# A change to a kernel

A Trainium2 kernel in raw Bass. Each change is traced through the code before it is run; then its result is given, and at the end why.

## The inputs

From the reference program:

~~~python
kernel_name = 'mk_flamingo_gated_d2_seqx_r4_cd4c29'
~~~

The reference program's inputs, by name, type and shape:

~~~text
x: float32 [1, 2048, 256]
ctx_1024: float32 [1, 1601, 256]
g_xattn: float32 [2]
g_ffn: float32 [2]
L0_xattn_Wq: float32 [256, 256]
L0_xattn_bq: float32 [256]
L0_xattn_Wkv: float32 [256, 512]
L0_xattn_bkv: float32 [512]
L0_xattn_Wo: float32 [256, 256]
L0_xattn_bo: float32 [256]
L0_ffn_weight: float32 [256, 256]
L0_ffn_bias: float32 [256]
L1_xattn_w_q: float32 [256, 1024]
L1_xattn_w_k: float32 [256, 1024]
L1_xattn_w_v: float32 [256, 1024]
L1_xattn_w_o: float32 [1024, 256]
L1_ffn_router_w: float32 [8, 256]
L1_ffn_w1: float32 [8, 256, 512]
L1_ffn_w2: float32 [8, 512, 256]
~~~

## The kernel

This version passes the check below. Parts that the changes do not touch are left out, as marked.

~~~python
from contextlib import ExitStack
import concourse.bass as bass
from concourse import mybir
from concourse.alu_op_type import AluOpType as ALU
F32, F16, BF16, U32 = mybir.dt.float32, mybir.dt.float16, mybir.dt.bfloat16, mybir.dt.uint32
I32 = mybir.dt.int32
ACT = mybir.ActivationFunctionType
AX = mybir.AxisListType
T = 2048
E = 256
C = 1601
H = 16
P = 128
NT = T // P
NB = T // 512
KT = -(-C // P)
KLAST = C - (KT - 1) * P
KC = E // P
NEXP = 8
FF = 512
EPS = 1e-5
REL = C - T
# ... lines 23 to 41 left out
        self.iters = self.groups * NB
# ... lines 43 to 61 left out
def chunk_plan(L, block):
# ... lines 63 to 68 left out
    at = [L.chunks * d // done[-1] for d in done] + [L.chunks] * (2 * (L.units - L.chunk_units))
    return [range(a, b) for a, b in zip(at, at[1:])]
def flamingo_gated_two_layer_kernel(nc, x, ctx, g_xattn, g_ffn, wq0, bq0, wkv0, bkv0, wo0, bo0, fw, fb,
                                    wq1, wk1, wv1, wo1, router, w1, w2, key_rows, query_rows, out):
    L0 = Layer(0, 4, 16, 16 ** -0.5)
    L1 = Layer(1, 2, 64, 64 ** -0.5)
    es = ExitStack()
    with es:
        def sb(name, shape, dt):
            return es.enter_context(nc.sbuf_tensor(name, shape, dt))
        def sem(name):
            return es.enter_context(nc.semaphore(name))
        X = sb("X", [P, NT, E], F32)
        XT = sb("XT", [P, KC, T], F32)
        CT = sb("CT", [P, KC, C + 7], F32)
        KS = sb("KS", [P, 2, 4, KT * P], F16)
        QS = sb("QS", [P, 2, 4, T], F16)
        QM = sb("QM", [P, 2, 4, T], BF16)
        PB = sb("PB", [P, PR, 512], F32)
        WOG = sb("WOG", [P, 2, E], F32)
        TAB = sb("TAB", [P, 3, TABW], F16)
        OO = sb("OO", [P, 2, 512], F32)
        ACC = sb("ACC", [P, 2, 512], F32)
        IDF = sb("IDF", [P, P], F32)
        IDH = sb("IDH", [P, 10, P], F16)
        SEL = sb("SEL", [P, P], F32)
        ONES = sb("ONES", [P, P], F32)
        WQ = sb("WQ", [P, 2, KC, P], F32)
        WK = sb("WK", [P, 2, KC, P], F32)
        MX = sb("MX", [P, 4, 4, NCH], F32)
        MN = sb("MN", [P, 4, 4], F32)
        MS = sb("MS", [P, 4, P], F16)
# ... lines 101 to 112 left out
        ROWS = sb("ROWS", [1, 3 * E], F32)
        RT = sb("RT", [P, KC, NEXP], F32)
        TW = sb("TW", [P, 4, NT], F32)
        IOT = sb("IOT", [P, NEXP], F32)
        BANK = [es.enter_context(nc.psum_tensor(f"bank{i}", [P, 512], F32)) for i in range(8)]
        XTf = XT[:, :, :].rearrange("p k t -> p (k t)")
        VG = XTf[:, 0:KT * P].rearrange("p (t c) -> p t c", c=P)
        WIN = XTf[:, KT * P:KT * P + (WINW + 1) // 2].bitcast(F16)
        REC = XTf[:, 3400:3912]
        JUNK = [XTf[:, 2700 + 204 * i:2904 + 204 * i].bitcast(BF16) for i in range(3)]
        Y = PB[:, 0:8, :].rearrange("p a c -> p (a c)").rearrange("p (i e) -> p i e", e=E)
        VST = PB[:, 8:12, :].rearrange("p a c -> p (a c)").rearrange("p (s c) -> p s c", s=2)
        QMf = QM[:, :, :, :].rearrange("p a b c -> p (a b c)")
        CX = QMf.bitcast(F32)[:, 0:KT * E].rearrange("p (i e) -> p i e", e=E)
        STG = QMf.bitcast(F16).rearrange("p (s n c) -> p s n c", s=2, n=4)
        QZ = [QMf.bitcast(F32)[:, i * NT * E:(i + 1) * NT * E].rearrange("p (i e) -> p i e", e=E) for i in range(2)]
        STM = [OO[:, :, :].rearrange("p a c -> p (a c)").bitcast(BF16),
               ACC[:, :, :].rearrange("p a c -> p (a c)").bitcast(BF16)]
        KSf = KS[:, :, :, :].rearrange("p a b c -> p (a b c)").bitcast(F32)
        QSf = QS[:, :, :, :].rearrange("p a b c -> p (a b c)").bitcast(F32)
# ... lines 133 to 138 stand in the diff
        QSh = QSf[:, 4096:8192].bitcast(F16)
        HH, HL = ([QSh[:, (2 * n + i) * 2048:(2 * n + i + 1) * 2048].rearrange("p (f t) -> p f t", f=4) for i in range(2)]
                  for n in range(2))
        QMh = QMf.bitcast(F16)
        XH, XL = (QMh[:, n * KC * T:(n + 1) * KC * T].rearrange("p (k t) -> p k t", k=KC) for n in range(2))
        half = lambda i, n, m: QMh[:, 2 * KC * T + (4 * i + 2 * n + m) * 1024:2 * KC * T + (4 * i + 2 * n + m + 1) * 1024]
        W1H, W1L = ([half(i, 0, m).rearrange("p (k f) -> p k f", k=KC) for i in range(2)] for m in range(2))
        W2H, W2L = ([half(i, 1, m).rearrange("p (k f) -> p k f", k=4) for i in range(2)] for m in range(2))
        WV = QSf[:, 0:KC * 1024].rearrange("p (k f) -> p k f", k=KC)
        TABf = TAB[:, :, :].rearrange("p a c -> p (a c)").bitcast(F32)
        wide = lambda i: TABf[:, i * NT * NEXP:(i + 1) * NT * NEXP].rearrange("p (i e) -> p i e", e=NEXP)
# ... lines 150 to 152 left out
        GE = TABf[:, 7 * NT * NEXP:8 * NT * NEXP].rearrange("p (e i) -> p e i", i=NT)
        def scratch(name, shape, dt):
            return nc.dram_tensor(name, shape, dt, kind="Internal").ap()
        QH_D = [scratch("qh0", (E, T), F16), scratch("qh1", (1024, T), F16)]
        QL_D = [scratch("ql0", (E, T), F16), scratch("ql1", (1024, T), F16)]
        QM_D = scratch("qm0", (E, T), BF16)
        KH_D = [scratch("kh0", (E, C), F16), scratch("kh1", (1024, C), F16)]
        KL_D = [scratch("kl0", (E, C), F16), scratch("kl1", (1024, C), F16)]
# ... lines 161 to 164 left out
        EBANK = BANK[6:8]
# ... lines 166 to 181 left out
        tp_evac_v = [sem(f"tp_evac_v{i}") for i in range(5)]
        ctx_t = 4
        w_loaded = [[sem(f"w_loaded{l}{p}") for p in range(2)] for l in range(2)]
        wv_loaded = [sem("wv_loaded0"), sem("wv_loaded1")]
        pj_done = [sem("pj_done0"), sem("pj_done1")]
# ... lines 187 to 192 stand in the diff
        v_out = [[sem(f"v_out{l}{p}") for p in range(2)] for l in range(2)]
        cleared = sem("cleared")
        stack_ld = [sem("stack_ld0"), sem("stack_ld1")]
        vg_ld = [[sem(f"vg_ld{l}{i}") for i in range(len(PIECES))] for l in range(2)]
        scored = [sem("scored0"), sem("scored1")]
# ... lines 198 to 211 left out
        x_added = [sem("x_added0"), sem("x_added1")]
# ... lines 213 to 216 left out
        fwt_evac, ff_done, ff_added = sem("fwt_evac"), sem("ff_done"), sem("ff_added")
# ... lines 218 to 226 left out
        def ge(eng, s, n, per, off):
            if isinstance(n, int) and n * per + off <= 0:
                return
            eng.wait_ge(s, n * per + off)
        block = es.enter_context(nc.Block())
        @block.sync
        def _(sp):
            def load(dst, src, s):
                sp.dma_start(dst, src).then_inc(s, 16)
# ... lines 236 to 250 stand in the diff
                w = 512 if l == 0 else 1024
                sp.dma_start(V_D[l][n * P:n * P + kr, :], VST[0:kr, par, 0:w]).then_inc(v_out[l][par], 16)
            def load_stacks(l, g, par):
                L = (L0, L1)[l]
                s = stack_ld[l]
                if not isinstance(g, int) or g:
                    sp.wait_ge(s, L.loads * g)
                    sp.sem_inc(sp_passed, 1)
                r = bass.ds(g * 64 if l == 0 else g * P, 64 if l == 0 else P)
                if l == 0:
                    heads = lambda d: d[r, :].rearrange("(h d) c -> d h c", d=16)
                    load(KS[0:16, par, :, 0:C], heads(KH_D[0]), s)
                    load(KS[16:32, par, :, 0:C], heads(KL_D[0]), s)
                    load(KS[32:48, par, :, 0:C], heads(KH_D[0]), s)
                    load(QS[0:16, par, :, :], heads(QH_D[0]), s)
                    load(QS[16:32, par, :, :], heads(QH_D[0]), s)
                    load(QS[32:48, par, :, :], heads(QL_D[0]), s)
                    rows = slice(ROW0, ROW0 + NROWS)
                    load(KS[rows, par, :, 0:C], key_rows[bass.ds(g, 1)].rearrange("g r c -> r g c")
                         .broadcast_to([NROWS, 4, C]), s)
                    load(QS[rows, par, :, :], query_rows, s)
                    load(QM[0:16, par, :, :], heads(QM_D), s)
                    load(QM[16:32, par, :, :], heads(QM_D), s)
                else:
                    heads = lambda d: d[r, :].rearrange("(h d) c -> d h c", d=64)
                    load(KS[0:64, par, 0:4:2, 0:C], heads(KH_D[1]), s)
                    load(KS[64:128, par, 0:4:2, 0:C], heads(KL_D[1]), s)
                    load(KS[0:64, par, 1:4:2, 0:C], heads(KH_D[1]), s)
                    load(QS[0:64, par, 0:4:2, :], heads(QH_D[1]), s)
                    load(QS[64:128, par, 0:4:2, :], heads(QH_D[1]), s)
                    load(QS[0:64, par, 1:4:2, :], heads(QL_D[1]), s)
                if l == 0:
                    for h in range(4):
                        load(WOG[32 * h:32 * h + 16, par, :], wo0[bass.ds(g * 64 + 16 * h, 16), :], s)
                else:
                    load(WOG[:, par, :], wo1[bass.ds(g * P, P), :], s)
            def load_values(l, g):
                L = (L0, L1)[l]
                for i, (t0, t1) in enumerate(PIECES):
                    if not (isinstance(g, int) and g == 0):
                        sp.wait_ge(pv_done[l], (g * NB - 1) * L.units + t1 * L.group)
                        sp.sem_inc(sp_passed, 1)
                    if t1 < KT:
                        v = V_D[l][t0 * P:t1 * P, :].rearrange("(t p) n -> p t n", p=P)
                        load(VG[:, t0:t1, :], v[:, :, bass.ds(g * P, P)], vg_ld[l][i])
                    else:
# ... lines 297 to 305 stand in the diff
                    sp.sem_inc(sp_passed, 1)
                    load_stacks(l, g, par)
                with sp.Fori(1, L.groups // 2) as k:
                    for par in range(2):
# ... lines 310 to 316 stand in the diff
            for m in range(KC):
                store_slice(0, m, m, slice(m * P, (m + 1) * P))
                sp.wait_ge(qm_done, 4 * (m + 1))
                sp.dma_start(QM_D[m * P:(m + 1) * P, :], STM[m][:, :]).then_inc(st_out[0][m], 16)
            for par in range(2):
                sp.wait_ge(st_out[0][par], 80)
                sp.wait_ge(v_out[0][par], 16 * (7 - par))
            sp.wait_ge(cleared, 4)
            attention_loads(0)
            sp.wait_ge(pv_done[0], L0.iters * L0.units)
# ... lines 327 to 346 stand in the diff
            def expert(e, par):
                load(W1S[par], w1[e].rearrange("(k p) f -> p k f", p=P) if isinstance(e, int)
                     else w1[bass.ds(e, 1)].rearrange("o (k p) f -> p (o k) f", p=P), w1_ld[par])
                load(W2S[par], w2[e].rearrange("(k p) f -> p k f", p=P) if isinstance(e, int)
                     else w2[bass.ds(e, 1)].rearrange("o (k p) f -> p (o k) f", p=P), w1_ld[par])
            expert(0, 0)
            expert(1, 1)
            with sp.Fori(0, NEXP // 2 - 1) as k:
                for par in range(2):
                    sp.wait_ge(w_split, (2 * k + par + 1) * 4)
                    sp.sem_inc(sp_passed, 1)
                    expert(2 * k + par + 2, par)
            sp.wait_ge(mo_added, NEXP * 8)
            sp.dma_start(out[0].rearrange("(i p) e -> p i e", p=P), X[:, :, :]).then_inc(out_done, 16)
            sp.wait_ge(out_done, 16)
        @block.gpsimd
        def _(pool):
# ... lines 364 to 391 left out
            nc.gpsimd.memset(KSf[:, :], 0.0).then_inc(cleared, 1)
            pool.wait_ge(pv_proj[0], KT)
            nc.gpsimd.memset(QSf[:, :], 0.0).then_inc(cleared, 1)
            for par in range(2):
                pool.wait_ge(st_out[0][par], 80)
            nc.gpsimd.memset(QMf.bitcast(F32), 0.0).then_inc(cleared, 1)
            pool.wait_ge(cleared, 3)
            nc.gpsimd.memset(KS[64:65, :, :, :], 1.0).then_inc(cleared, 1)
            def window(nt):
                qb = nt % 4
                if not (isinstance(nt, int) and nt == 0):
                    pool.wait_ge(mx_reduced[0], nt * L0.chunks)
                at = (3 - qb) * 256 + (TAB0 - REL - 3 * P - 3 * 512) // 2
                nc.gpsimd.tensor_copy(WIN[:, :].bitcast(I32), TAB[:, 0, :].bitcast(I32)[:, bass.ds(at, (WINW + 1) // 2)]
                                      ).then_inc(win_ready, 1)
            pool.wait_ge(cleared, 4)
# ... lines 408 to 420 stand in the diff
                    for h in range(2):
                        u = 2 * t + h
                        pool.wait_ge(exp_done[1], L1.units * n + u + 1)
                        if t == 2:
                            pool.wait_ge(acc_begun, 2 * n + h + 1)
# ... lines 426 to 430 left out
            with pool.Fori(1, L1.iters) as n:
                sums(n)
            def split_weights(e, pair, par):
                pool.wait_ge(w1_ld[par], 32 * (pair + 1))
                ge(pool, mo_done, e, 8, -8)
# ... lines 436 to 444 left out
                for w, high, low in weights:
                    nc.gpsimd.tensor_tensor(out=low[par], in0=w[par], in1=high[par], op=ALU.subtract).then_inc(w_split, 1)
# ... lines 447 to 452 left out
        def _(act):
            def load(dst, src):
                act.dma_start(dst, src).then_inc(small_loaded, 16)
# ... lines 456 to 460 left out
            with nc.allow_non_contiguous_dma(reason="small"):
                load(BQ[:, :, 0], bq0.rearrange("(k p) -> p k", p=P))
                load(BK[:, :], bkv0[0:E].rearrange("(k p) -> p k", p=P))
                for k in range(KC):
                    load(RT[:, k, :], router.rearrange("e (k p) -> k p e", p=P)[k])
            act.wait_ge(small_loaded, SMALL)
            nc.scalar.activation(GATE[:, :], GRAW[:, :], ACT.Tanh).then_inc(gates, 1)
            def take_transposes(stage, dst, n, even):
                for j in range(n):
                    if (j % 2 == 0) == even:
                        act.wait_ge(tp_done[stage], j + 1)
                        d, w = dst(j)
                        nc.scalar.activation(d, BANK[j % 4][:, 0:w], ACT.Copy).then_inc(tp_evac_a[stage], 1)
            def ctx_dst(j):
                k, b = j & 1, j >> 1
                w = min(512, C - 512 * b)
                return CT[:, k, 512 * b:512 * b + w], w
            def xt_dst(j):
                k, b = j & 1, j >> 1
                return XT[:, k, 512 * b:512 * b + 512], 512
# ... lines 481 to 489 stand in the diff
                    for j in range(1 + l):
                        b = (1 + l) * n + j
                        act.wait_ge(pv_proj[l], b + 1)
                        src = BANK[b % 8][0:kr, 0:w]
                        if l == 0:
                            nc.scalar.activation(VST[0:kr, par, 0:512].rearrange("p (h c) -> p h c", c=32)[:, :, 0:16],
                                                 src.rearrange("p (h c) -> p h c", c=16), ACT.Copy).then_inc(v_evac[l], 1)
# ... lines 497 to 504 stand in the diff
                    if l == 0:
                        bias = BQ[:, m, 0:1] if j < 4 else BK[:, m:m + 1]
                        nc.scalar.activation(dst, BANK[j][:, 0:w], ACT.Identity, bias=bias).then_inc(hi_done[l], 1)
                        if j < 4:
# ... lines 509 to 515 stand in the diff
                    act.wait_ge(m_turned[l], nt + 1)
                slot = h if l == 0 else 2 * h + 1
                nc.scalar.activation(QS[64:65, par, slot, bass.ds(qb * 512, 512)],
                                     EBANK[1][32 * h:32 * h + 1, :], ACT.Copy).then_inc(m_row[l], 1)
            def attend(l, n, last):
                L = (L0, L1)[l]
                first = isinstance(n, int) and n == 0
                for u in range(L.units):
# ... lines 524 to 539 left out
                    if not last and L.turn_at < u <= L.turn_at + L.group:
                        m_row_of(l, n + 1, u - L.turn_at - 1)
            def take_output(l, e):
                act.wait_ge(pv_done[l], (L0, L1)[l].units * (e + 1))
                ge(act, on_done[l], e, 1, 0)
                nc.scalar.activation(OO[:, 0, :], OBANK[:, :], ACT.Copy).then_inc(osb_done[l], 1)
            def attention(l):
                L = (L0, L1)[l]
                for h in range(L.group):
                    m_row_of(l, 0, h)
                attend(l, 0, False)
                with act.Fori(1, L.iters - 1) as n:
                    attend(l, n, False)
                attend(l, L.iters - 1, True)
                take_output(l, L.iters - 1)
            take_transposes(ctx_t, ctx_dst, 8, True)
# ... lines 556 to 576 stand in the diff
            take_transposes(3, xt_dst, 8, True)
            act.wait_ge(tp_evac_a[3], 4)
            act.wait_ge(tp_evac_v[3], 4)
            for b in range(4):
                for k in range(KC):
                    at = slice(512 * b, 512 * b + 512)
                    nc.scalar.activation(XH[:, k, at], XT[:, k, at], ACT.Copy).then_inc(x_high, 1)
            act.wait_ge(e_in, 1)
            nc.scalar.activation(TW[:, 1, :], TW[:, 0, :], ACT.Exp).then_inc(e_out, 1)
            def gelus(e):
                for b in range(4):
                    for f in range(4):
                        i = 4 * b + f
                        act.wait_ge(h_mm, e * 16 + i + 1)
                        if f == 0:
                            ge(act, mo_done, e * 4 + b, 2, -2)
                        for dst in (HT, HH):
# ... lines 594 to 599 left out
        def _(dve):
# ... lines 601 to 605 left out
            def normalise(stage):
                for i in range(NT):
                    nc.vector.bn_stats(STAT[:, i, :], X[:, i, :]).then_inc(stats, 1)
                dve.wait_ge(stats, 32 * stage + NT)
                for i in range(NT):
                    nc.vector.bn_aggr(MV[:, i, :], STAT[:, i, :]).then_inc(stats, 1)
                dve.wait_ge(stats, 32 * stage + 2 * NT)
# ... lines 613 to 619 left out
                for i in range(NT):
                    nc.vector.tensor_scalar(Y[:, i, :], X[:, i, :], MV[:, i, 0:1], RS[:, i:i + 1],
                                            ALU.subtract, ALU.mult).then_inc(y_ready[stage], 1)
            def take_transposes(stage, n, dst):
                for j in range(1, n, 2):
                    dve.wait_ge(tp_done[stage], j + 1)
                    d, w = dst(j)
                    nc.vector.tensor_copy(d, BANK[j % 4][:, 0:w]).then_inc(tp_evac_v[stage], 1)
# ... lines 628 to 652 left out
            for m in range(9):
                nc.vector.tensor_scalar(IDH[:, m, :], IDF[:, :], 4.0 * 2.0 ** -m, None, ALU.mult)
            nc.vector.tensor_copy(IDH[:, 9, :], IDF[:, :]).then_inc(tables, 1)
            for h in range(H):
                nc.vector.memset(SLOPE4[:, h:h + 1], 4.0 * 2.0 ** (-(h + 1) / 2))
            d = KSf[:, 0:TABW]
# ... lines 659 to 662 left out
            link(nc.vector.tensor_scalar(a, d, ROOT_HALF, None, ALU.mult))
            link(nc.vector.tensor_copy(TAB[:, 1, :], a))
            nc.vector.tensor_tensor(TAB[:, 2, :], a, TAB[:, 1, :], ALU.subtract).then_inc(tables, 1)
            dve.wait_ge(small_loaded, SMALL)
            nc.vector.tensor_tensor(BQ[:, :, 1], BQ[:, :, 0], QSC[:, :], ALU.mult).then_inc(biases, 1)
            v = VST[:, :, 0:512].rearrange("p s (h c) -> p s h c", c=32)
# ... lines 669 to 676 stand in the diff
                    w = 512 if j < 4 else min(512, C - 512 * b)
                    at = slice(512 * b, 512 * b + w)
                    hi, lo = (STG[:, par, (0 if j < 4 else 2) + i, at] for i in range(2))
                    if l == 0:
                        nc.vector.scalar_tensor_tensor(out=lo, in0=BANK[j][:, 0:w],
# ... lines 682 to 688 stand in the diff
                k0, w = CHUNKS[ch]
                dve.wait_ge(mx_scored[l], L.chunks * nt + c + 1)
                src = MBANK[c % 3][:, 0:w]
                if l == 0:
                    if c == 0:
                        dve.wait_ge(win_ready, nt + 1)
                    dve.sem_inc(dve_passed, 1)
                    at = (3 - i) * P + k0
                    ins = nc.vector.tensor_tensor_reduce(out=JUNK[c % 3][:, 0:w], in0=src, in1=WIN[:, at:at + w], scale=1.0,
# ... lines 698 to 702 left out
            def negate_max(l, nt):
                L = (L0, L1)[l]
# ... lines 705 to 707 left out
                cols = MS[:, :, 0:32 * L.group:32].rearrange("p i h -> p h i")
                mx = MX[:, 0:L.group, :, :]
                if l == 0:
# ... lines 711 to 713 left out
                    nc.vector.tensor_tensor(cols, MN[:, :, :], s4, ALU.mult).then_inc(m_neg[l], 1)
                else:
                    nc.vector.tensor_reduce(cols, mx, axis=AX.X, op=ALU.max, negate=True).then_inc(m_neg[l], 1)
            def reciprocal_piece(l, e, i):
# ... lines 718 to 720 left out
                at = slice(w * i, w * i + w)
                nc.vector.reciprocal(REC[:, at], EBANK[0][:, at]).then_inc(rec_done[l], 1)
# ... lines 723 to 726 left out
            def add_heads(l, e, j):
# ... lines 728 to 731 left out
                nc.vector.scalar_tensor_tensor(out=xs, in0=EBANK[j][:, :], scalar=GATE[:, l:l + 1], in1=xs,
                                               op0=ALU.mult, op1=ALU.add).then_inc(x_added[l], 1)
# ... lines 734 to 777 left out
            dve.wait_ge(y_ready[0], NT)
            nc.vector.scalar_tensor_tensor(out=X[:, :, :], in0=BANK[7][:, 0:E].unsqueeze(1).broadcast_to([P, NT, E]),
                                           scalar=GATE[:, 0:1], in1=X[:, :, :], op0=ALU.mult,
                                           op1=ALU.add).then_inc(bo_added, 1)
            for m in range(KC):
                low_parts(0, m, m)
            dve.wait_ge(bo_added, 1)
            attention(0)
            dve.wait_ge(fw_loaded, 16)
            quantise(FW, FZ[0], FZ[1], KC, fw_q)
            dve.wait_ge(x_added[0], 2 * L0.iters)
            normalise(1)
# ... lines 790 to 796 stand in the diff
                xs = X[:, 2 * j:2 * j + 2, :].rearrange("p i e -> p (i e)")
                nc.vector.scalar_tensor_tensor(out=xs, in0=BANK[j % 8][:, :], scalar=GATE[:, 2:3], in1=xs,
                                               op0=ALU.mult, op1=ALU.add).then_inc(ff_added, 1)
            dve.wait_ge(ff_added, NT // 2)
            dve.wait_ge(tp_done[1], 8)
            normalise(2)
            take_transposes(2, 8, xt_dst)
            with dve.Fori(0, 4) as k:
# ... lines 805 to 807 left out
            dve.wait_ge(x_added[1], 2 * L1.iters)
# ... lines 809 to 811 left out
            link(nc.vector.tensor_copy(LG[:, :, :].rearrange("p i e -> p (i e)"), BANK[7][:, 0:NT * NEXP]))
            for b in range(4):
                for k in range(KC):
                    dve.wait_ge(x_high, 2 * b + k + 1)
                    at = slice(512 * b, 512 * b + 512)
                    nc.vector.tensor_tensor(XL[:, k, at], XT[:, k, at], XH[:, k, at], ALU.subtract).then_inc(x_low, 1)
            for i in range(NT):
                nc.vector.max(TOP[:, i, :], LG[:, i, :]).then_inc(top_done, 1)
            dve.wait_ge(top_done, NT)
            for i in range(NT):
                nc.vector.max_index(TIX[:, i, :], TOP[:, i, :], LG[:, i, :]).then_inc(top_done, 1)
            nc.vector.tensor_tensor(TW[:, 0, :], TOP[:, :, 1], TOP[:, :, 0], ALU.subtract).then_inc(e_in, 1)
# ... lines 824 to 828 left out
            dve.wait_ge(top_done, 2 * NT)
# ... lines 830 to 838 left out
            def hidden_low(e, b):
                for f in range(4):
# ... lines 841 to 843 left out
                    nc.vector.tensor_tensor(HL[b & 1][:, f, :], HT[b & 1][:, f, :], HH[b & 1][:, f, :],
                                            ALU.subtract).then_inc(h_low, 1)
# ... lines 846 to 870 left out
        def _(pe):
            mm = nc.tensor.matmul
            def turn(stage, n, fill, first):
                for j in range(n):
                    if j >= 4:
                        pe.wait_ge((tp_evac_a, tp_evac_v)[j % 2][stage], j // 2 - 1)
                    fill(j, BANK[j % 4]).then_inc(tp_done[stage], 1)
            def ctx_bank(j, bank):
                k, b = j & 1, j >> 1
                for i in range(4 * b, min(4 * b + 4, KT)):
                    kr = keys(i)
                    last = nc.tensor.transpose(bank[:, (i & 3) * P:(i & 3) * P + kr], CX[0:kr, i, k * P:k * P + P],
                                               IDF[0:kr, 0:kr])
                return last
            def token_bank(ready):
                def fill(j, bank):
                    k, b = j & 1, j >> 1
                    pe.wait_ge(ready, min(4 * b + 4, ready_all.get(id(ready), NT)))
                    for i in range(4):
                        last = nc.tensor.transpose(bank[:, i * P:i * P + P], Y[:, 4 * b + i, k * P:k * P + P], IDF[:, :])
# ... lines 891 to 896 left out
            def values(l):
                pe.wait_ge(wv_loaded[l], 16)
                for n in range(KT):
                    kr = keys(n)
                    for j in range(1 + l):
                        b = (1 + l) * n + j
                        if b >= 8:
                            pe.wait_ge(v_evac[l], b - 7)
                        o = BANK[b % 8][0:kr, 0:256 if l == 0 else 512]
                        for k in range(KC):
                            last = mm(o, CT[:, k, n * P:n * P + kr], WV[:, k, 0:256] if l == 0 else WV[:, k, 512 * j:512 * j + 512],
                                      start=k == 0, stop=l == 1 and k == KC - 1)
                        if l == 0:
# ... lines 910 to 915 stand in the diff
                    if j == 0:
                        for s, c in ((hi_done[l], 8), (lo_done[l], 8)) + (((qm_done, 4),) if l == 0 else ()):
                            ge(pe, s, m, c, 0)
                    b = j & 3
                    w = 512 if j < 4 else min(512, C - 512 * b)
                    for k in range(KC):
                        src = XT if j < 4 else CT
                        last = mm(BANK[j][:, 0:w], (WQ if j < 4 else WK)[:, par, k, :], src[:, k, 512 * b:512 * b + w],
                                  start=k == 0, stop=k == KC - 1)
                    last.then_inc(pj_done[l], 1)
            def chunk(l, nt, c):
                L = (L0, L1)[l]
# ... lines 928 to 933 left out
                at = bass.ds(qb * 512 + P * i, P)
                lhs, rhs = (QM[:, par, h, at], KS[:, par, h, k0:k0 + w]) if l == 0 else \
                    (QS[:, par, 2 * h, at], KS[:, par, 2 * h, k0:k0 + w])
                mm(MBANK[c % 3][:, 0:w], lhs, rhs, start=True, stop=True).then_inc(mx_scored[l], 1)
            def turn_maxima(l, nt):
                pe.wait_ge(m_neg[l], nt + 1)
                ge(pe, x_added[l], nt - 1, 2, 0)
                for i in range(4):
                    last = mm(EBANK[1][:, P * i:P * i + P], MS[:, i, :], IDH[:, 9, :], start=True, stop=True)
                last.then_inc(m_turned[l], 1)
            def score(l, n, u, block):
# ... lines 945 to 953 left out
                if l == 0 and side(t, block) == SIDE[block]:
                    last = mm(o, KS[:, par, h, kt], QS[:, par, h, qs], start=True, stop=True)
                elif l == 0:
                    mm(o, KS[0:ROW0, par, h, kt], QS[0:ROW0, par, h, qs], start=True, stop=False)
                    m = 2 * g + (h + 1) // 2
                    at = slice(block * 512 + TAB0 + REL - t * P, block * 512 + TAB0 + REL - t * P + 512)
                    for half in ((0,) if h & 1 else (1, 2)):
                        last = mm(o, IDH[:, m, 0:kr], TAB[:, half, at], start=False, stop=half != 1)
                else:
                    mm(o, KS[:, par, 2 * h, kt], QS[:, par, 2 * h, qs], start=True, stop=False)
                    last = mm(o, KS[:, par, 2 * h + 1, kt], QS[:, par, 2 * h + 1, qs], start=False, stop=True)
                last.then_inc(scored[l], 1)
            def weigh(l, n, u):
# ... lines 967 to 977 left out
                mm(OBANK[s, :], VG[0:kr, t, s], PB[0:kr, u % PR, :], start=t == 0, stop=t == KT - 1).then_inc(pv_done[l], 1)
            def denominators(l, e):
                ge(pe, x_added[l], e, 2, 0)
                if l == 0:
                    pe.wait_ge(osb_done[l], e + 1)
                    last = mm(EBANK[0][:, :], SEL[:, :], OO[:, 0, :], start=True, stop=True)
                else:
                    pe.wait_ge(p_added, L1.adds * (e + 1))
                    for h in range(2):
                        last = mm(EBANK[0][64 * h:64 * h + 64, :], ONES[:, 0:64], ACC[:, h, :], start=True, stop=True)
                last.then_inc(den_done[l], 1)
            def output(l, e):
                g, qb, par = split(e)
                pe.wait_ge(on_done[l], e + 1)
                for i in range(4):
                    last = mm(EBANK[i >> 1][:, E * (i & 1):E * (i & 1) + E], OO[:, 1, P * i:P * i + P], WOG[:, par, :],
                              start=True, stop=True)
                    if i & 1:
                        last.then_inc(wo_done[l], 1)
# ... lines 997 to 1017 left out
            def attention(l):
# ... lines 1019 to 1034 left out
                for u in range(L.units - LAG, L.units):
                    weigh(l, L.iters - 1, u)
                denominators(l, L.iters - 1)
                output(l, L.iters - 1)
# ... lines 1039 to 1045 left out
            mm(BANK[7][:, 0:E], ONES[0:1, :], ROWS[0:1, E:2 * E], start=True, stop=True).then_inc(bo_done, 1)
            pe.wait_ge(bo_added, 1)
            values(0)
            for m in range(KC):
                project(0, m, 0, m)
            for s, c in ((hi_done[0], 8), (lo_done[0], 8), (qm_done, 4)):
# ... lines 1052 to 1066 stand in the diff
                    mm(o, XT[:, k, i * P:i * P + P], FWT[:, k, :], start=k == 0, stop=False)
                last = mm(o, ONES[0:1, :], ROWS[0:1, 2 * E:3 * E], start=False, stop=True)
# ... lines 1069 to 1084 stand in the diff
            turned(3)
            for i in range(NT):
                for k in range(KC):
                    last = mm(BANK[7][:, NEXP * i:NEXP * i + NEXP], XT[:, k, i * P:i * P + P], RT[:, k, :],
                              start=k == 0, stop=k == KC - 1)
            last.then_inc(lg_done, 1)
            def up(e, b, pair, par):
                if b == 0:
                    pe.wait_ge(w_split, 4 * (e + 1))
                for f in range(4):
                    i = 4 * b + f
                    ge(pe, h_act, e, 32, 2 * (i - 3))
                    at = slice(512 * b, 512 * b + 512)
                    for k in range(KC):
                        for w, x in ((W1H, XH), (W1H, XL), (W1L, XH)):
                            last = mm(BANK[i % 4][:, :], w[par][:, k, f * P:f * P + P], x[:, k, at],
                                      start=k == 0 and w is W1H and x is XH, stop=k == KC - 1 and w is W1L)
                    last.then_inc(h_mm, 1)
            def down(e, b, par):
                for i in range(4):
# ... lines 1105 to 1109 left out
                    for f in range(4):
                        for h, w in ((HH, W2H), (HL, W2H), (HH, W2L)):
                            last = mm(BANK[4 + (2 * b + i // 2) % 4][:, E * (i & 1):E * (i & 1) + E],
                                      h[b & 1][:, f, P * i:P * i + P], w[par][:, f, :],
                                      start=f == 0 and h is HH and w is W2H, stop=f == 3 and w is W2L)
                    if i % 2:
                        last.then_inc(mo_done, 1)
# ... lines 1117 to 1144 left out
    one = np.ones(C)
    return np.stack([np.stack([a * 4.0 ** -g for a in (k, one) * 3]) for g in range(4)]).astype(np.float16)
def query_rows():
# ... lines 1148 to 1150 left out
    rows = np.zeros((NROWS, 4, T), np.float16)
# ... lines 1152 to 1156 left out
def kernel(**inputs):
# ... lines 1158 to 1167 left out
    rows = {"key_rows": key_rows(), "query_rows": query_rows()}
    for name, a in rows.items():
        arrays[name] = a
        args.append(nc.dram_tensor(name, a.shape, F16, kind="ExternalInput").ap())
# ... lines 1172 to 1174 left out
~~~

## The check

Each version is built for the chip and then run in the instruction-level simulator with its race detector on. The run must end, and the outputs must be finite and agree with the reference within bounds. A version can fail by a data race, a semaphore race, a deadlock, NaN or inf, wrong values, a read of memory that it has not written, or a refusal by the build. The simulator fills memory that was never written with NaN and refuses most reads of bytes that still belong to an earlier tile. The race detector takes semaphore waits and drains, with what follows from them, as order. Queue order serves between TensorE's matmuls and transposes, except in the row-tile case below; on another engine it does not order a compute instruction's write after an earlier compute instruction's read, whatever the distance. It also counts as data races, when nothing orders them, two engines on one PSUM bank and 32-partition quadrant, reads included; two matmuls from different row tiles of one tiling mode into one bank and quadrant; and two Pool instructions in which different Q7 cores both read or both write the same 16 partitions, the cores being counted from each operand's start partition. A wait on an engine's compute instruction covers its earlier compute instructions. Most reads of SBUF or PSUM bytes last written under another tensor's name are refused, padding included.

## Change 1, to the kernel above

~~~diff
--- before.py
+++ after.py
@@ -133,6 +133,8 @@
         FW = KSf[:, 0:KC * E].rearrange("p (i e) -> p i e", e=E)
         FZ = [KSf[:, (1 + i) * KC * E:(2 + i) * KC * E].rearrange("p (i e) -> p i e", e=E) for i in range(2)]
         FWT = KSf[:, 3 * KC * E:4 * KC * E].rearrange("p (k o) -> p k o", k=KC)
+        STK = KSf[:, 2048:2048 + 2 * KT * P].bitcast(F16).rearrange("p (s n c) -> p s n c", s=2, n=2)
+        KF = KSf[:, 2048 + 2 * KT * P:2048 + 2 * KT * P + 1024].rearrange("p (s c) -> p s c", s=2)
         W1S = [KSf[:, i * 1024:(i + 1) * 1024].rearrange("p (k f) -> p k f", k=KC) for i in range(2)]
         W2S = [KSf[:, (2 + i) * 1024:(3 + i) * 1024].rearrange("p (k f) -> p k f", k=4) for i in range(2)]
         HT = [QSf[:, i * 2048:(i + 1) * 2048].rearrange("p (f t) -> p f t", f=4) for i in range(2)]
@@ -187,6 +189,10 @@
         hi_done = [sem("hi_done0"), sem("hi_done1")]
         lo_done = [sem("lo_done0"), sem("lo_done1")]
         qm_done = sem("qm_done")
+        wk_loaded = [sem("wk_loaded0"), sem("wk_loaded1")]
+        kj_done = sem("kj_done")
+        k_evac, k_low = sem("k_evac"), sem("k_low")
+        k_out = [sem("k_out0"), sem("k_out1")]
         st_out = [[sem(f"st_out{l}{p}") for p in range(2)] for l in range(2)]
         pv_proj = [sem("vp_done0"), sem("vp_done1")]
         v_evac = [sem("v_evac0"), sem("v_evac1")]
@@ -236,15 +242,23 @@
             load(CX[:, 0:KT - 1, :], ctx[0, 0:(KT - 1) * P, :].rearrange("(i p) e -> p i e", p=P), ctx_loaded)
             load(CX[0:KLAST, KT - 1, :], ctx[0, (KT - 1) * P:C, :], ctx_loaded)
             load(X[:, :, :], x[0].rearrange("(i p) e -> p i e", p=P), x_loaded)
-            def proj_weights(l, m, par, cols):
-                wq, wk = (wq0, wkv0) if l == 0 else (wq1, wk1)
-                load(WQ[:, par, :, :], wq.rearrange("(k p) n -> p k n", p=P)[:, :, cols], w_loaded[l][par])
-                load(WK[:, par, :, :], wk.rearrange("(k p) n -> p k n", p=P)[:, :, cols], w_loaded[l][par])
+            def query_weights(l, par, cols):
+                load(WQ[:, par, :, :], (wq0, wq1)[l].rearrange("(k p) n -> p k n", p=P)[:, :, cols], w_loaded[l][par])
+            def key_weights(l, par, cols):
+                load(WK[:, par, :, :], (wkv0, wk1)[l].rearrange("(k p) n -> p k n", p=P)[:, :, cols],
+                     w_loaded[0][par] if l == 0 else wk_loaded[par])
             def store_slice(l, m, par, rows):
+                tiles = 8 if l == 0 else 4
                 for s in (hi_done[l], lo_done[l]):
-                    ge(sp, s, m, 8, 8)
-                for d, n, w in ((QH_D, 0, T), (QL_D, 1, T), (KH_D, 2, C), (KL_D, 3, C)):
+                    ge(sp, s, m, tiles, tiles)
+                for d, n, w in ((QH_D, 0, T), (QL_D, 1, T), (KH_D, 2, C), (KL_D, 3, C))[:tiles // 2]:
                     sp.dma_start(d[l][rows, :], STG[:, par, n, 0:w]).then_inc(st_out[l][par], 16)
+            def store_keys(m):
+                rows, par = slice(m * P, (m + 1) * P), m & 1
+                sp.wait_ge(k_evac, 8 * m + 8)
+                sp.wait_ge(k_low, 4 * m + 4)
+                for d, n in ((KH_D, 0), (KL_D, 1)):
+                    sp.dma_start(d[1][rows, :], STK[:, par, n, 0:C]).then_inc(k_out[par], 16)
             def store_values(l, n, par):
                 kr = keys(n)
                 ge(sp, v_evac[l], n, 1 + l, 1 + l)
@@ -297,9 +311,11 @@
                         load(VG[0:KLAST, KT - 1, :], V_D[l][t0 * P:C, bass.ds(g * P, P)], vg_ld[l][i])
             def attention_loads(l):
                 L = (L0, L1)[l]
-                load_stacks(l, 0, 0)
+                if l == 0:
+                    load_stacks(l, 0, 0)
                 load_values(l, 0)
-                load_stacks(l, 1, 1)
+                if l == 0:
+                    load_stacks(l, 1, 1)
                 def next_group(g, par):
                     load_values(l, g - 1)
                     sp.wait_ge(wo_done[l], 2 * NB * (g - 1))
@@ -310,7 +326,8 @@
                         next_group(2 * k + par, par)
                 load_values(l, L.groups - 1)
             for m in range(KC):
-                proj_weights(0, m, m, slice(m * P, (m + 1) * P))
+                query_weights(0, m, slice(m * P, (m + 1) * P))
+                key_weights(0, m, slice(m * P, (m + 1) * P))
             load(WV[:, :, 0:E], wkv0.rearrange("(k p) n -> p k n", p=P)[:, :, E:2 * E], wv_loaded[0])
             for n in range(KT):
                 store_values(0, n, n & 1)
@@ -327,20 +344,34 @@
             load(FW[:, :, :], fw.rearrange("(i p) e -> p i e", p=P), fw_loaded)
             load(WV[:, :, :], wv1.rearrange("(k p) n -> p k n", p=P), wv_loaded[1])
             for m in range(2):
-                proj_weights(1, m, m, slice(m * P, (m + 1) * P))
+                key_weights(1, m, slice(m * P, (m + 1) * P))
+                query_weights(1, m, slice(m * P, (m + 1) * P))
             for n in range(KT):
                 store_values(1, n, n & 1)
-            with sp.Fori(0, 3) as k:
+            for m in range(8):
+                store_keys(m)
+                if m < 6:
+                    key_weights(1, m & 1, slice((m + 2) * P, (m + 3) * P))
+            def store_queries(k, par, more):
+                m = 2 * k + par
+                store_slice(1, m, par, bass.ds(m * P, P))
+                if more:
+                    query_weights(1, par, bass.ds((m + 2) * P, P))
+            for par in range(2):
+                store_queries(0, par, True)
+            sp.wait_ge(cleared, 7)
+            for par in range(2):
+                sp.wait_ge(k_out[par], 4 * 32)
+                sp.wait_ge(st_out[1][par], 32)
+                load_stacks(1, par, par)
+            with sp.Fori(1, 3) as k:
                 for par in range(2):
-                    m = 2 * k + par
-                    store_slice(1, m, par, bass.ds(m * P, P))
-                    proj_weights(1, m + 2, par, bass.ds((m + 2) * P, P))
+                    store_queries(k, par, True)
             for par in range(2):
-                store_slice(1, 6 + par, par, slice((6 + par) * P, (7 + par) * P))
+                store_queries(3, par, False)
             for par in range(2):
-                sp.wait_ge(st_out[1][par], 4 * 64)
+                sp.wait_ge(st_out[1][par], 4 * 32)
                 sp.wait_ge(v_out[1][par], 16 * (7 - par))
-            sp.wait_ge(cleared, 7)
             attention_loads(1)
             sp.wait_ge(pv_done[1], L1.iters * L1.units)
             sp.wait_ge(x_added[1], 2 * L1.iters)
@@ -408,13 +439,28 @@
             window(0)
             with pool.Fori(1, L0.iters) as nt:
                 window(nt)
-            pool.wait_ge(ff_done, NT // 2)
-            nc.gpsimd.memset(KS[64:128, :, 1:4:2, :].bitcast(F32), 0.0).then_inc(cleared, 1)
+            def keys_low(m):
+                par = m & 1
+                for j in range(4):
+                    b, w = j, min(512, C - 512 * j)
+                    at = slice(512 * b, 512 * b + w)
+                    pool.wait_ge(k_evac, 8 * m + 2 * j + 2)
+                    if j == 0 and m >= 2:
+                        pool.wait_ge(k_out[par], 32 * (m // 2))
+                    nc.gpsimd.tensor_tensor(out=STK[:, par, 1, at], in0=KF[:, j & 1, 0:w], in1=STK[:, par, 0, at],
+                                            op=ALU.subtract).then_inc(k_low, 1)
+            for m in range(4):
+                keys_low(m)
             pool.wait_ge(pv_proj[1], 2 * KT)
             nc.gpsimd.memset(QS[64:128, :, 1:4:2, :].bitcast(F32), 0.0).then_inc(cleared, 1)
+            for m in range(4, 8):
+                keys_low(m)
+            pool.wait_ge(ff_done, NT // 2)
+            for par in range(2):
+                pool.wait_ge(k_out[par], 4 * 32)
+            nc.gpsimd.memset(KS[64:128, :, 1:4:2, :].bitcast(F32), 0.0).then_inc(cleared, 1)
             pool.wait_ge(cleared, 6)
             nc.gpsimd.memset(KS[64:65, :, 1:4:2, :], 1.0).then_inc(cleared, 1)
-            pool.wait_ge(cleared, 7)
             def sums(n):
                 for t in range(2, KT):
                     kr = keys(t)
@@ -481,9 +527,9 @@
             def root(stage):
                 act.wait_ge(var_ready, stage + 1)
                 nc.scalar.activation(SD[:, :], VE[:, :], ACT.Sqrt).then_inc(sd_ready, 1)
-            def take_values(l):
+            def take_values(l, tiles):
                 w = E if l == 0 else 512
-                for n in range(KT):
+                for n in tiles:
                     kr, par = keys(n), n & 1
                     if n >= 2:
                         act.wait_ge(v_out[l][par], 16 * (n // 2))
@@ -497,8 +543,8 @@
                         else:
                             nc.scalar.activation(VST[0:kr, par, 512 * j:512 * j + 512], src, ACT.Copy).then_inc(v_evac[l], 1)
             def high_parts(l, m, par):
-                for j in range(8):
-                    act.wait_ge(pj_done[l], 8 * m + j + 1)
+                for j in range(8 if l == 0 else 4):
+                    act.wait_ge(pj_done[l], (8 if l == 0 else 4) * m + j + 1)
                     b = j & 3
                     w = 512 if j < 4 else min(512, C - 512 * b)
                     dst = STG[:, par, 0 if j < 4 else 2, 512 * b:512 * b + w]
@@ -509,7 +555,19 @@
                             nc.scalar.activation(STM[m][:, 512 * b:512 * b + 512], BANK[j][:, :], ACT.Identity,
                                                  bias=BQ[:, m, 1:2], scale=QSC[:, m:m + 1]).then_inc(qm_done, 1)
                     else:
-                        nc.scalar.activation(dst, BANK[j][:, 0:w], ACT.Copy).then_inc(hi_done[l], 1)
+                        nc.scalar.activation(dst, BANK[4 * par + j][:, :], ACT.Copy).then_inc(hi_done[l], 1)
+            def keys_high(m):
+                par = m & 1
+                if m >= 2:
+                    act.wait_ge(k_out[par], 32 * (m // 2))
+                for j in range(4):
+                    w = min(512, C - 512 * j)
+                    act.wait_ge(kj_done, 4 * m + j + 1)
+                    nc.scalar.activation(STK[:, par, 0, 512 * j:512 * j + w], BANK[4 + j][:, 0:w],
+                                         ACT.Copy).then_inc(k_evac, 1)
+                    if 4 * m + j >= 2:
+                        act.wait_ge(k_low, 4 * m + j - 1)
+                    nc.scalar.activation(KF[:, j & 1, 0:w], BANK[4 + j][:, 0:w], ACT.Copy).then_inc(k_evac, 1)
             def m_row_of(l, nt, h):
                 g, qb, par = split(nt)
                 if h == 0:
@@ -556,21 +614,28 @@
             root(0)
             take_transposes(0, xt_dst, 8, True)
             act.wait_ge(vst_const, 1)
-            take_values(0)
+            take_values(0, range(KT))
             act.wait_ge(biases, 1)
             for m in range(KC):
                 high_parts(0, m, m)
             attention(0)
+            take_values(1, range(5))
             root(1)
+            take_values(1, range(5, KT))
+            for m in range(4):
+                keys_high(m)
             take_transposes(1, xt_dst, 8, True)
+            for m in range(4, 6):
+                keys_high(m)
             root(2)
+            for m in range(6, 8):
+                keys_high(m)
             take_transposes(2, xt_dst, 8, True)
-            take_values(1)
             for par in range(2):
                 high_parts(1, par, par)
             with act.Fori(1, 4) as k:
                 for par in range(2):
-                    act.wait_ge(st_out[1][par], 64 * k)
+                    act.wait_ge(st_out[1][par], 32 * k)
                     high_parts(1, 2 * k + par, par)
             attention(1)
             root(3)
@@ -669,8 +734,8 @@
             link(nc.vector.memset(v[:, :, :, 16:32], 0.0))
             nc.vector.memset(v[:, :, :, 16:17], 1.0).then_inc(vst_const, 1)
             def low_parts(l, m, par):
-                for j in range(8):
-                    dve.wait_ge(hi_done[l], 8 * m + j + 1)
+                for j in range(8 if l == 0 else 4):
+                    dve.wait_ge(hi_done[l], (8 if l == 0 else 4) * m + j + 1)
                     if l == 0 and j < 4:
                         dve.wait_ge(qm_done, 4 * m + j + 1)
                     b = j & 3
@@ -682,7 +747,7 @@
                                                        scalar=BQ[:, m, 0:1] if j < 4 else BK[:, m:m + 1], in1=hi,
                                                        op0=ALU.add, op1=ALU.subtract).then_inc(lo_done[l], 1)
                     else:
-                        nc.vector.tensor_tensor(lo, BANK[j][:, 0:w], hi, ALU.subtract).then_inc(lo_done[l], 1)
+                        nc.vector.tensor_tensor(lo, BANK[4 * par + j][:, :], hi, ALU.subtract).then_inc(lo_done[l], 1)
             def chunk_max(l, nt, c):
                 L = (L0, L1)[l]
                 h, i, ch = c >> 4, (c >> 2) & 3, c & 3
@@ -790,7 +855,7 @@
             dve.wait_ge(y_ready[1], NT)
             quantise(Y, QZ[0], QZ[1], NT, xd_ready)
             dve.wait_ge(fwt_done, 1)
-            nc.vector.tensor_copy(FWT.rearrange("p k o -> p (k o)"), BANK[4][:, :]).then_inc(fwt_evac, 1)
+            nc.vector.tensor_copy(FWT.rearrange("p k o -> p (k o)"), BANK[3][:, :]).then_inc(fwt_evac, 1)
             take_transposes(1, 8, xt_dst)
             for j in range(NT // 2):
                 dve.wait_ge(ff_done, j + 1)
@@ -910,6 +975,26 @@
                             last = mm(o, ONES[0:1, 0:kr], ROWS[0:1, 0:E], start=False, stop=True)
                         last.then_inc(pv_proj[l], 1)
                 pe.wait_ge(v_evac[l], (1 + l) * KT)
+            def project_keys(m):
+                par = m & 1
+                pe.wait_ge(wk_loaded[par], 16 * (m // 2 + 1))
+                for j in range(4):
+                    if m:
+                        pe.wait_ge(k_evac, 8 * (m - 1) + 2 * j + 2)
+                    w = min(512, C - 512 * j)
+                    for k in range(KC):
+                        last = mm(BANK[4 + j][:, 0:w], WK[:, par, k, :], CT[:, k, 512 * j:512 * j + w],
+                                  start=k == 0, stop=k == KC - 1)
+                    last.then_inc(kj_done, 1)
+            def project_queries(m, half, par):
+                pe.wait_ge(w_loaded[1][par], 16 * (half + 1))
+                for s in (hi_done[1], lo_done[1]):
+                    ge(pe, s, m, 4, -4)
+                for j in range(4):
+                    for k in range(KC):
+                        last = mm(BANK[4 * par + j][:, :], WQ[:, par, k, :], XT[:, k, 512 * j:512 * j + 512],
+                                  start=k == 0, stop=k == KC - 1)
+                    last.then_inc(pj_done[1], 1)
             def project(l, m, half, par):
                 pe.wait_ge(w_loaded[l][par], 32 * (half + 1))
                 for j in range(8):
@@ -1052,15 +1137,19 @@
                 pe.wait_ge(s, c * KC)
             pe.wait_ge(tables, 3)
             attention(0)
+            pe.wait_ge(x_added[0], 2 * L0.iters)
+            values(1)
             pe.wait_ge(fw_q, 1)
-            pe.wait_ge(x_added[0], 2 * L0.iters)
             for k in range(KC):
                 for i in range(KC):
-                    last = nc.tensor.transpose(BANK[4][:, (2 * k + i) * P:(2 * k + i + 1) * P], FW[:, i, k * P:k * P + P], IDF[:, :])
+                    last = nc.tensor.transpose(BANK[3][:, (2 * k + i) * P:(2 * k + i + 1) * P], FW[:, i, k * P:k * P + P], IDF[:, :])
             last.then_inc(fwt_done, 1)
+            for m in range(4):
+                project_keys(m)
+            pe.wait_ge(fwt_evac, 1)
             turn(1, 8, token_bank(xd_ready), None)
             turned(1)
-            pe.wait_ge(fwt_evac, 1)
+            pe.wait_ge(k_evac, 32)
             for i in range(NT):
                 o = BANK[i // 2 % 8][:, E * (i & 1):E * (i & 1) + E]
                 for k in range(KC):
@@ -1069,16 +1158,18 @@
                 if i & 1:
                     last.then_inc(ff_done, 1)
             pe.wait_ge(ff_added, NT // 2)
+            for m in range(4, 8):
+                project_keys(m)
             turn(2, 8, token_bank(y_ready[2]), None)
             turned(2)
-            values(1)
+            pe.wait_ge(k_evac, 64)
             for par in range(2):
-                project(1, par, 0, par)
+                project_queries(par, 0, par)
             with pe.Fori(1, 4) as k:
                 for par in range(2):
-                    project(1, 2 * k + par, k, par)
+                    project_queries(2 * k + par, k, par)
             for s in (hi_done[1], lo_done[1]):
-                pe.wait_ge(s, 64)
+                pe.wait_ge(s, 32)
             attention(1)
             pe.wait_ge(x_added[1], 2 * L1.iters)
             turn(3, 8, token_bank(y_ready[3]), None)
~~~

### Trace

1. Hunks in order.
- `STK` (KSf words 2048..5375, f16, [2][2][1664]) and `KF` (5376..6399, [2][512]) are new aliases of `KS`.
- New semaphores `wk_loaded`, `kj_done`, `k_evac`, `k_low`, `k_out`.
- SP: weight loads split; layer-1 `store_slice` counts 4 tiles and 2 DMAs; new `store_keys`.
- `attention_loads(1)` drops its first two `load_stacks`.
- SP layer 0: same loads through the new helpers.
- SP layer 1: keys stored first, `load_stacks(1, par, par)` moved ahead of the query loop.
- Pool: `keys_low`, memsets of `QS` and `KS` reordered, trailing `cleared` 7 wait removed.
- ACT: `take_values` takes a tile range; `high_parts(1)` reads `BANK[4*par+j]`; new `keys_high` on banks 4..7; new order.
- DVE: `low_parts(1)` on `BANK[4*par+j]`; `FWT` copied from `BANK[3]`.
- PE: `project_keys`, `project_queries`; `values(1)` moved up; FW transposes into `BANK[3]`.

2. Space. KT = 13, so `KS` holds 2·4·1664 f16 = 6656 words. `KF` ends at 6400, inside. `FW`, `FZ`, `FWT` take words 0..2047; `STK` starts at 2048, so no overlap. All are views of `KS`, so the name matches.

3. `values(1)` moved up: is `VST` free? `VST = PB[:, 8:12]`, `Y = PB[:, 0:8]`: disjoint. `PB` was last read by PE `weigh` of layer 0. ACT's write follows `act.wait_ge(pv_proj[l], b + 1)`, a later PE instruction, which covers those reads. `WV` lies in `QS` words 0..2047 and is loaded after `sp.wait_ge(pv_done[0], L0.iters * L0.units)`. Banks 6, 7 (`EBANK`) are read by DVE `add_heads`; `pe.wait_ge(x_added[0], 2 * L0.iters)` stands first. `values` ends on `v_evac` 26, so all eight banks are drained before the `BANK[3]` transposes and `project_keys(0)`.

4. `BANK[3]`: written up to `fwt_done`, read by DVE, rewritten by `turn(1)` at j = 3 after `pe.wait_ge(fwt_evac, 1)`. `project_keys` meanwhile uses 4..7 only; `turn` uses `j % 4`. The feed-forward uses banks 0..7 after `turned(1)` and `k_evac` 32 = 8·4, all reads of keys 0..3. `project_keys(4)` follows `ff_added` 8. `project_queries` follows `k_evac` 64. Only ACT reads key banks, so no ACT/DVE pair meets there.

5. Key pipeline by hand. `keys_high(m)` adds 2 to `k_evac` per j. PE at m = 1, j = 0 waits `k_evac` 2: both reads of bank 4. At m = 7, j = 3 it waits 48+8 = 56, bank 7 of m = 6. `KF[:, j & 1]` for index i = 4m+j was read by Pool at index i−2, which raises `k_low` to i−1; ACT waits `4 * m + j - 1`: i = 2 waits 1, i = 31 waits 30. Pool waits `8m+2j+2`, covering both inputs. All Pool operands are SBUF, start at partition 0, 128 partitions. First write of `STK`/`KF` over layer-0 `KS`: `kj_done` comes from PE after all layer-0 scores.

6. `STK` reuse. m = 2 overwrites par 0 after `k_out[0]` 32 on both ACT and Pool; m = 7 waits `k_out[1]` 96. Can 32 be met by mixed DMAs? `store_keys(2)` waits `k_evac` 24, which follows ACT's wait of 32, so 32 is exactly the two DMAs of m = 0. Columns 0:1601 are written (512·3+65) and stored.

7. `WK` reload. `key_weights(m+2)` follows `store_keys(m)` with `k_evac` 8m+8, which follows `kj_done` 4m+4, the last read of `WK[:, par]`. `wk_loaded[0]` 32 cannot start before PE has passed its wait of 16. `WQ` reload follows `hi_done[1]` 4m+4, hence `pj_done` 4m+4. Waits 16·(half+1) match one DMA per load.

8. Deadlock? ACT order: values 0..4, `root(1)`, values 5..12, keys 0..3, transposes 1, keys 4, 5, `root(2)`, keys 6, 7, transposes 2. PE: values, FW, keys 0..3, turn 1, ff, keys 4..7, turn 2. `fw_q` precedes `normalise(1)` on DVE, so it needs no root. Keys 4, 5 need `ff_added`, which needs nothing on ACT later than transposes 1, taken earlier. `project_keys(6)` needs `k_evac` 42.., given before `root(2)`; `root(2)` needs only DVE's `var_ready`. SP stores values 0..12 before keys, as ACT produces them. `cleared` 7 needs `k_out` 128 on both, issued earlier on SP. No cycle appears.

9. Pool memsets. `QS[64:128, :, 1:4:2]`, par 0 slot 1, is words 1024..2047 of `WV`; `pv_proj[1]` 26 covers PE's reads. `KS[64:128, :, 1:4:2]`: par 0 slot 1 is words 832..1663 (`FZ`, `FWT`), covered by `ff_done` 8; the other slots lie in `STK`/`KF`, covered by `k_out` 128, which follows `k_low` 32 and `k_evac` 64. `cleared`: 4 + 1 + 1 = 6, then 7. The removed trailing wait precedes `sums`, whose first printed wait is `exp_done[1]`, downstream of SP's `cleared` 7.

10. Early `load_stacks(1, par, par)`. Is its source ready? Group par reads rows par·128 of `KH_D/KL_D` (`k_out` 128) and `QH_D/QL_D` (slice m = par, `st_out[1][par]` 32). Destinations `KS`, `QS`, `WOG`: freed by `cleared` 7 and `x_added[0]`. `load_stacks(1, 1, 1)` waits `stack_ld[1]` for group 0 as before. `STG` is in `QM`, untouched by these loads.

11. Is `st_out[1][par]` 32 unambiguous? SP waits it before `store_queries(1, …)`. ACT waits `32 * k`; the store of m = 2k+par waits `hi_done` 4m+4, after that wait. k = 3 waits 96; final 128. DVE's `lo` write follows `hi_done`, so it inherits the order. `STG` over `QZ`: queries follow `turned(2)`, after quantise.

12. Query banks. `ge(pe, s, m, 4, -4)`: m = 0, 1 skip; m = 2 waits 4, tiles of m = 0 in banks 0..3; m = 7 waits 24, covering m = 5 in banks 4..7. DVE reads bank 4par+j after `hi_done` 4m+j+1 while ACT has moved to the next bank. Final waits 32 = 8·4.

13. `VG`, `WIN`, `JUNK`, `REC` alias `XT`. `load_values(1, 0)` follows `st_out` 128, hence all reads of `XT` by `project_queries`. `v_out` 112 and 96 match 7 and 6 stores. ACT's first `XT` write of stage 1 follows `tp_done[1]`, after layer 0.

14. `w_loaded[1][par]` and `wk_loaded[par]` are separate semaphores, each with one DMA in flight. `load_stacks(1, 0, 0)` could finish before PE ends its projections; PE's attention waits are in lines left out.

15. Weighing. Every traced write has a wait chain to its earlier readers, counts agree, and no cycle forms. The riskiest new access is `load_stacks(1, par, par)` and the `KS` memset landing on `STK`/`KF`; `pool.wait_ge(k_out[par], 4 * 32)` and `sp.wait_ge(cleared, 7)` close it. The forecast is a pass, with a data race in the left-out lines as the remaining risk.

Verdict before the run: it passes the check (chance of passing: 74 in 100).

### Result

The version failed with a data race.

~~~text
RaceCondition: Serialization hazard (Pool instruction with Q7 core 4 writing SBUF partitions 64-79 then Pool instruction with Q7 core 0 writing SBUF partitions 64-79): the earlier instruction is Pool instruction #66 and engine Pool is only synchronized with Pool instructions through #64 when the current instruction issues; two Q7 cores both reading, or both writing, the same 16 SBUF partitions at the same time can corrupt data and hang the Pool engine (seen on trn2 hardware). Make the Pool engine wait for the earlier instruction's completion before it issues the current one.
Earlier instruction:
I-714 :  PL TensorTensor wait:S[k_evac]>=32 out=[dt.float16@KS_set+10624:[[13312, 128], [1, 65]]] in=[dt.float32@KS_set+5888:[[6656, 128], [1, 65]], dt.float16@KS_set+8960:[[13312, 128], [1, 65]]] op=AluOpType.subtract  update:S[k_low]++1
Current instruction:
I-716 :  PL Memset wait:S[vp_done1]>=26 out=[dt.float32@QS_set+525312:[[8192, 64], [2048, 4], [1, 1024]]] mode=Const constant=0  update:S[cleared]++1
~~~

## Trying a fix

The earlier instruction, I-714, is Pool #66: `keys_low(3)` at j = 3, since it waits `k_evac` 8·3+2·3+2 = 32 and has width 65. It starts at partition 0, so core 4 writes partitions 64-79. The current one, I-716, is the memset of `QS[64:128, :, 1:4:2, :]`; it starts at 64, so core 0 writes 64-79. Its `pv_proj[1]` wait (`vp_done1`) says nothing of `k_low`. The only order comes from I-714's `k_evac` 32, before which ACT waited `k_low` 14: Pool #64. The change set this off by placing the memset between `keys_low` calls. It needs `k_low` 16 first. The same slip follows: `keys_low(4)` never waits for the memset and needs `cleared` 5. The later `KS` memset is covered through `k_out` 128 and SP's `k_low` 32.

~~~diff
--- before.py
+++ after.py
@@ -453,5 +453,7 @@
                 keys_low(m)
             pool.wait_ge(pv_proj[1], 2 * KT)
+            pool.wait_ge(k_low, 16)
             nc.gpsimd.memset(QS[64:128, :, 1:4:2, :].bitcast(F32), 0.0).then_inc(cleared, 1)
+            pool.wait_ge(cleared, 5)
             for m in range(4, 8):
                 keys_low(m)
~~~

Four `keys_low` calls raise `k_low` to 16, and the memset raises `cleared` from 4 to 5, so both waits ask for increments already issued on Pool and cannot deadlock. They order both changes of start partition. The `KS` memsets both start at 64, and `sums` waits `exp_done[1]`, which is downstream of `cleared` 7. The remaining risk is a different fault, hidden until now, in the early stack loads or in left-out attention lines. Chance of passing: 77 in 100.

The patched version passed the check.

The run confirms that the two waits together remove the race; neither was run alone, nor was the version run on a chip. The patch cures the fault, giving up only overlap between the `QS` memset and its `keys_low` neighbours. "The only order comes from" is too strong: `k_out[1]` 32 in `keys_low(3)` also orders Pool work, but only to `k_low` 8. That `exp_done[1]` is "downstream of `cleared` 7" rests partly on left-out lines.

## Why change 1 failed

The check text states the deciding rule: two Pool instructions with no wait chain or drain between them race when different Q7 cores, counted from each operand's start partition, both read or both write the same 16 partitions, even in different tensors. In the passing kernel the `QS` memset followed the `KS[64:128, ...]` memset, with the same start partition, and `pool.wait_ge(cleared, 6)` came after both.

The message reports corruption and hangs on trn2. The Trainium skill, "GPSIMD Engine Reference", agrees that consecutive Pool instructions are no barrier between cores.

The trace in hindsight. Step 9 went wrong. It closed the `QS` memset with "`pv_proj[1]` 26 covers PE's reads", testing only earlier users of the same bytes. Step 5 had noted "All Pool operands are SBUF, start at partition 0, 128 partitions" for `keys_low`, yet no step set that beside the slice `64:128` in the next Pool instruction. The check text prints the core rule, and the diff shows no wait in between for the last two `k_low` increments, nor a `cleared` wait before `keys_low(4)`. The patched version, which adds both, passed.

Step 15 placed the remaining risk "in the left-out lines"; the deciding lines were printed. In step 9, "the other slots lie in `STK`/`KF`" is slightly off: par 1 slot 3 is words 5824..6655, and `KF` ends at 6400.

To carry over. When a change adds or reorders Pool instructions, compare the start partition of each operand with those of the earlier Pool instructions not yet known to be complete, whatever tensors they touch. Where the starts differ and both write (or both read) the same partitions, look for a wait chain that reaches the earlier one's completion count.
